# A change to a kernel

A Trainium2 kernel in raw Bass. Each change is traced through the code before it is run; then its result is given, and at the end why.

## The kernel

This version passes the check below. Lines that stand in the diff are not repeated here, as marked.

~~~python
from contextlib import ExitStack
import concourse.bass as bass
import concourse.mybir as mybir
import numpy as np
F32 = mybir.dt.float32
F32R = mybir.dt.float32r
I32 = mybir.dt.int32
ALU = mybir.AluOpType
ACT = mybir.ActivationFunctionType
F, D, P = 32, 64, 128
BATCH, BLK = 2048, 512
# ... lines 12 to 19 stand in the diff
QCH = 16
NCH = NQUAD // QCH
# ... lines 22 to 32 stand in the diff
    i, m = DUOS[d]
    return [pair_index(i, j) if j > i else None for j in (2 * m, 2 * m + 1)]
EMPTY = [d for d in range(NDUO) if halves(d)[0] is None]
def quad_runs(n):
    runs = []
    for c, p in enumerate(h for d in range(4 * n, 4 * n + 4) for h in halves(d)):
        if p is None:
            continue
        if runs and runs[-1][0] + runs[-1][2] == c and runs[-1][1] + runs[-1][2] == p:
            runs[-1][2] += 1
        else:
            runs.append([c, p, 1])
    return [(c * D, p, k) for c, p, k in runs]
def quad_spans(n):
    spans = []
    for c, _, k in quad_runs(n):
        if spans and spans[-1][1] == c:
            spans[-1][1] = c + k * D
        else:
            spans.append([c, c + k * D])
# ... lines 53 to 120 stand in the diff
            def store_z(b, c):
                sp.wait_ge(z_copied, NCH * b + c + 1)
                sp.dma_start(z_dram[b, :, c, :], z_out[:, :]).then_inc(z_stored, 16)
            for n in range(NQUAD):
                if n >= NWRAW:
                    sp.wait_ge(w_ready, n - NWRAW + 1)
# ... lines 127 to 138 stand in the diff
                    lower, upper = halves(d)
                    if lower is None:
                        sp.dma_start(w1_dram[r, c, :].rearrange("(a n) -> a n", n=D), zeros).then_inc(w1_moved, 16)
                        sp.dma_start(w1_dram[r + 1:r + 2, c, :], w_top1[upper:upper + 1, :]).then_inc(w1_moved, 16)
# ... lines 143 to 153 stand in the diff
            nc.gpsimd.memset(pick[:, :], 0.0).then_inc(const_set, 1)
            pool.wait_ge(const_set, 2)
            nc.gpsimd.affine_select(out=ident[:, :], in_=ident[:, :], compare_op=ALU.not_equal, fill=1.0,
                                    base=0, pattern=[[-1, P]], channel_multiplier=1).then_inc(consts, 1)
            pool.wait_ge(consts, 1)
# ... lines 159 to 181 stand in the diff
                body(b)
        @block.scalar
        def _(act):
# ... lines 185 to 250 stand in the diff
                            step = m1 - m0
# ... lines 252 to 389 stand in the diff
                pe.wait_ge(h1_ready, K1 * (b + 1))
                for q in range(K2):
                    n = K2 * b + q
                    if n >= 2:
                        pe.wait_ge(h2_ready, n - 1)
                    for c in range(K1):
                        last = nc.tensor.matmul(h2_ps[:, n % 2, :], w2[:, c, q * P:(q + 1) * P], h1T[:, b % 2, c, :],
                                                start=c == 0, stop=c == K1 - 1)
                    last.then_inc(h2_in_psum, 1)
                pe.wait_ge(h2_ready, K2 * (b + 1))
# ... lines 400 to 433 stand in the diff
    nc = bacc.Bacc("TRN2", target_bir_lowering=False, num_devices=1)
    arrays, tensors = {}, {}
    for name, value in inputs.items():
        a = np.ascontiguousarray(value)
        arrays[f"in_{name}"] = a
        tensors[name] = nc.dram_tensor(f"in_{name}", a.shape, mybir.dt.from_np(a.dtype), kind="ExternalInput").ap()
    tensors["y"] = nc.dram_tensor("out_y", (BATCH, 1), F32, kind="ExternalOutput").ap()
    build(nc, tensors)
    result = run_bass_kernel_spmd(nc, [arrays], core_ids=[0])
    return result.results[0]["out_y"]
~~~

## The check

Each version is built for the chip and then run in the instruction-level simulator with its race detector on. The run must end, and the outputs must be finite and agree with the reference within bounds. A version can fail by a data race, a semaphore race, a deadlock, NaN or inf, wrong values, a read of memory that it has not written, or a refusal by the build. The simulator fills memory that was never written with NaN and refuses most reads of bytes that still belong to an earlier tile.

## Change 1, to the kernel above

~~~diff
--- before.py
+++ after.py
@@ -12,8 +12,10 @@
 NBLK = BATCH // BLK
 TB = BLK // P
 DUO = 2 * D
+NPAIR = F * (F - 1) // 2
+NM = F // 2
 GROUPS = list(range(F - 2, -1, -1))
-DUOS = [(i, m) for i in GROUPS for m in range((i + 1) // 2, F // 2)]
+DUOS = [(i, m) for i in GROUPS for m in sorted(range((i + 1) // 2, NM), reverse=i == 0)]
 NDUO = len(DUOS)
 NUNIT = NDUO // 2
 NQUAD = NDUO // 4
@@ -22,11 +24,15 @@
 NGRP = len(GROUPS)
 FIRST = {i: next(d for d, (g, _) in enumerate(DUOS) if g == i) for i in GROUPS}
 LAST = {i: max(d for d, (g, _) in enumerate(DUOS) if g == i) for i in GROUPS}
-NRAW = 4
+LAST_UNIT = {m: max(d for d, (_, k) in enumerate(DUOS) if k == m) // 2 for m in range(NM)}
+NROWS = 4
 NWRAW = 2
 NPROD = 4
-NLEFT = 2
-LAG = 2
+NLEFT = 3
+NTWICE = 3
+LAG = 4
+W_AHEAD = 3
+W_PART = 4 * QCH
 def pair_index(i, j):
     return i * F - i * (i + 1) // 2 + (j - i - 1)
 def halves(d):
@@ -53,68 +59,136 @@
     return spans
 def z_row(d):
     return d // (4 * QCH), 32 * (d % 4) + 2 * (d // 4 % QCH)
+def twice_slots():
+    slots, place = {}, 0
+    for i in GROUPS:
+        slots[i] = place % NTWICE
+        place += 2 if i in (8, 5) else 1
+    return slots
+SLOT = twice_slots()
+def before_in_ring(slots, order, x):
+    at = order.index(x)
+    for k in range(at - 1, at - 1 - len(order), -1):
+        if slots[order[k]] == slots[x]:
+            return (0 if k >= 0 else -1), order[k]
 def block_steps():
-    steps = [("twin", F // 2 - 1), ("f", F - 2), ("x", F // 2 - 1), ("twin", F // 2 - 2)]
-    n = 0
-    for i in GROUPS:
-        if i > 0:
-            if (i - 1) % 2 == 0:
-                steps.append(("x", (i - 1) // 2))
-            steps.append(("f", i - 1))
-            if (i - 1) % 2 == 0 and i > 1 and i < F - 1:
-                steps.append(("twin", (i - 1) // 2 - 1))
-        for d in range(FIRST[i], LAST[i] + 1):
-            steps.append(("left", d))
-            if d == 4 * n + 3 + LAG:
-                steps.append(("sum", n))
-                n += 1
-    return steps + [("sum", k) for k in range(n, NQUAD)]
+    before = {d: [] for d in range(NDUO)}
+    at = 0
+    for i in GROUPS[2:]:
+        _, user = before_in_ring(SLOT, GROUPS, i)
+        free = FIRST[min(i + 2, F - 2)] if user != i + 2 else FIRST[i + 1]
+        if i % 2 == 1:
+            at_lo = min(at + 4, FIRST[i])
+            before[at_lo].append(("lo", i // 2, 0))
+            free = max(free, min(at_lo + 4, FIRST[i]))
+        at = max(at, free)
+        before[at].append(("f", i, 0))
+        if i % 2 == 0 and i > 0:
+            before[at].append(("x", i // 2 - 1, 0))
+    for at, kind, v in ((4, "x", NM - 1), (6, "lo", NM - 1), (8, "f", F - 2), (8, "x", NM - 2),
+                        (11, "lo", NM - 2), (13, "f", F - 3)):
+        before[FIRST[0] + at].append((kind, v, 1))
+    steps = []
+    for d in range(NDUO):
+        steps += before[d] + [("left", d, 0)]
+        n, rest = divmod(d - 3 - LAG, 4)
+        if rest == 0:
+            steps.append(("sum", n % NQUAD, 0 if n >= 0 else -1))
+    return steps
+PROLOGUE = [("x", NM - 1, 0), ("lo", NM - 1, 0), ("f", F - 2, 0),
+            ("x", NM - 2, 0), ("lo", NM - 2, 0), ("f", F - 3, 0)]
+STEPS = block_steps()
+def steps_of(first, last):
+    steps = [s for s in STEPS if not (first and s[2] < 0) and not (last and s[2] > 0)]
+    if last:
+        steps += [(kind, v, 0) for kind, v, o in STEPS if o < 0]
+    return (PROLOGUE if first else []) + steps
+F_COUNT = {i: F - 1 - i for i in GROUPS}
+X_COUNT = {m: NM - m for m in range(NM)}
 def wait(engine, semaphore, value):
     if not isinstance(value, int) or value > 0:
         engine.wait_ge(semaphore, value)
-STEPS = block_steps()
-F_COUNT = {i: F - 1 - i for i in GROUPS}
-X_COUNT = {m: F // 2 - m for m in range(F // 2)}
-def interactions(nc, ids, tables, w_pair, w_top1, z_dram, w1_dram):
+def over_blocks(engine, body):
+    body(0, True, False)
+    with engine.Fori(1, NBLK - 1) as b:
+        body(b, False, False)
+    body(NBLK - 1, False, True)
+def build(nc, t):
+    H1, H2 = t["W_top2"].shape
+    ND = t["dense_ctx"].shape[1]
+    K1, K2 = H1 // P, H2 // P
+    tables = [t[f"tbl_{f}"] for f in range(F)]
+    w_top1 = t["W_top1"]
+    z_dram = nc.dram_tensor("z_dram", (NBLK, P, NCH, BLK), F32, kind="Internal").ap()
+    w1_dram = nc.dram_tensor("w1_dram", (P, NCH, H1), F32, kind="Internal").ap()
     with ExitStack() as ctx:
         sb = lambda name, shape, dt=F32: ctx.enter_context(nc.sbuf_tensor(name, shape, dt))
         ps = lambda name, shape: ctx.enter_context(nc.psum_tensor(name, shape, F32))
         sem = lambda name: ctx.enter_context(nc.semaphore(name))
-        w_split = sb("w_split", [P, NDUO, DUO], F32R)
+        ident = sb("ident", [P, P])
+        pick = sb("pick", [P, 64])
         w_raw = sb("w_raw", [P, NWRAW, 4 * DUO])
-        xT = sb("xT", [P, F // 2, BLK])
-        x_split = sb("x_split", [P, 2, 2, BLK], F32R)
-        rows = sb("rows", [P, NRAW, TB, 4, D])
+        xT = sb("xT", [P, NM, BLK])
+        x_parts = sb("x_parts", [P, 2, BLK], F32R)
+        x_twice = sb("x_twice", [P, NTWICE, 2, BLK], F32R)
+        rows = sb("rows", [P, NROWS, TB, 2, D])
         prod = sb("prod", [P, NPROD, 2, BLK])
         z_out = sb("z_out", [P, BLK])
         ids_now = sb("ids_now", [P, TB, F], I32)
-        ident = sb("ident", [P, P])
-        pick = sb("pick", [P, 64])
+        with nc.sbuf_tensor("w_split_a", [P, W_PART, DUO], F32R) as w_a, \
+                nc.sbuf_tensor("w_split_b", [P, NDUO - W_PART, DUO], F32R) as w_b:
+            pass
+        w1 = sb("w1", [P, NCH, H1])
+        w2 = sb("w2", [P, K1, H2])
+        w1d = sb("w1d", [ND, H1])
+        w3 = sb("w3", [P, K2])
+        b1 = sb("b1", [P, K1])
+        b2 = sb("b2", [P, K2])
+        dense = sb("dense", [P, BATCH // P, ND])
+        zT = [sb(f"zT{b}", [P, NCH, BLK]) for b in range(NBLK)]
+        h1T = sb("h1T", [P, 2, K1, BLK])
+        h2T = sb("h2T", [P, 2, K2, BLK])
+        denseT = sb("denseT", [ND, BATCH])
+        y_sb = sb("y_sb", [1, BATCH])
+        N_TOP_IN = 7
+        def w_cols(d, a, e):
+            part, d = (w_a, d) if d < W_PART else (w_b, d - W_PART)
+            return part[:, :, :].rearrange("p d c -> p (d c)")[:, DUO * d + a:DUO * d + e]
         left = ps("left", [P, 2 * NLEFT, BLK])
         z_ps = ps("z_ps", [P, BLK])
-        f_ps = ps("f_ps", [P, 2, BLK])
         x_ps = ps("x_ps", [P, BLK])
+        h1_ps, h2_ps, y_ps, d_ps = left[:, 0:2, :], left[:, 2:4, :], left[0:1, 4, :], x_ps[0:ND, :]
         ids_loaded = sem("ids_loaded")
         const_set = sem("const_set")
         consts = sem("consts")
         w_zeroed = sem("w_zeroed")
-        rows_loaded = [sem(f"rows_loaded{r}") for r in range(NRAW)]
+        rows_loaded = [sem(f"rows_loaded{r}") for r in range(NROWS)]
         w_loaded = [sem(f"w_loaded{r}") for r in range(NWRAW)]
         w_hi = sem("w_hi")
         w_ready = sem("w_ready")
         pairs_begun = sem("pairs_begun")
-        twinned = sem("twinned")
-        f_in_psum = sem("f_in_psum")
         x_in_psum = sem("x_in_psum")
-        f_hi = sem("f_hi")
+        x_ready = sem("x_ready")
+        x_hi = sem("x_hi")
+        x_lo = sem("x_lo")
         f_ready = sem("f_ready")
-        x_ready = sem("x_ready")
         left_done = sem("left_done")
         prod_ready = sem("prod_ready")
         sum_done = sem("sum_done")
         z_copied = sem("z_copied")
         z_stored = sem("z_stored")
         w1_moved = sem("w1_moved")
+        top_in = sem("top_in")
+        zT_in = [sem(f"zT_in{b}") for b in range(NBLK)]
+        d_in_psum = sem("d_in_psum")
+        d_ready = sem("d_ready")
+        h1_in_psum = sem("h1_in_psum")
+        h1_ready = sem("h1_ready")
+        h2_in_psum = sem("h2_in_psum")
+        h2_ready = sem("h2_ready")
+        y_in_psum = sem("y_in_psum")
+        y_ready = sem("y_ready")
+        y_out = sem("y_out")
         block = ctx.enter_context(nc.Block())
         @block.sync
         def _(sp):
@@ -127,12 +201,12 @@
                 for c, p, k in quad_runs(n):
                     for half in (0, D):
                         sp.dma_start(w_raw[half:half + D, n % NWRAW, c:c + k * D].rearrange("d (p e) -> d p e", e=D),
-                                     w_pair[p:p + k, :, :].rearrange("p d e -> d p e")).then_inc(w_loaded[n % NWRAW], 16)
+                                     t["L0_rec_W"][p:p + k, :, :].rearrange("p d e -> d p e")).then_inc(w_loaded[n % NWRAW], 16)
                 if n % QCH == 8 and n > QCH:
                     store_z(0, n // QCH - 1)
             store_z(0, NCH - 1)
             sp.wait_ge(w_zeroed, 1)
-            zeros = w_split[0:8, EMPTY[0], 0:D].bitcast(F32)
+            zeros = w_cols(EMPTY[0], 0, D)[0:8, :].bitcast(F32)
             for c in range(NCH):
                 for d in range(4 * QCH * c, 4 * QCH * (c + 1)):
                     _, r = z_row(d)
@@ -143,11 +217,33 @@
                     else:
                         sp.dma_start(w1_dram[r:r + 2, c, :], w_top1[lower:lower + 2, :]).then_inc(w1_moved, 16)
                 store_z(1, c)
-            with sp.Fori(2, NBLK) as b:
+            with sp.Fori(2, NBLK - 1) as b:
                 for c in range(NCH):
                     store_z(b, c)
+            store_z(NBLK - 1, 0)
+            sp.wait_ge(left_done, NDUO * (NBLK - 1) + W_PART)
+            sp.wait_ge(w1_moved, 16 * (NDUO + len(EMPTY)))
+            sp.wait_ge(z_stored, 16 * NCH * (NBLK - 1))
+            sp.dma_start(w1[:, :, :], w1_dram[:, :, :]).then_inc(top_in, 16)
+            sp.dma_start(w2[:, :, :], t["W_top2"].rearrange("(k p) n -> p k n", p=P)).then_inc(top_in, 16)
+            sp.dma_start(w1d[:, :], w_top1[NPAIR:NPAIR + ND, :]).then_inc(top_in, 16)
+            sp.dma_start(dense[:, :, :], t["dense_ctx"].rearrange("(t p) k -> p t k", p=P)).then_inc(top_in, 16)
+            sp.dma_start(b1[:, :], t["b_top1"].rearrange("(k p) -> p k", p=P), allow_slow_non_contiguous=True).then_inc(top_in, 16)
+            sp.dma_start(b2[:, :], t["b_top2"].rearrange("(k p) -> p k", p=P), allow_slow_non_contiguous=True).then_inc(top_in, 16)
+            sp.dma_start(w3[:, :], t["W_top3"].rearrange("(k p) o -> p (k o)", p=P), allow_slow_non_contiguous=True).then_inc(top_in, 16)
+            for b in range(2):
+                sp.dma_start(zT[b][:, :, :], z_dram[b, :, :, :]).then_inc(zT_in[b], 16)
+            for c in range(1, NCH - 1):
+                store_z(NBLK - 1, c)
+            sp.wait_ge(left_done, NDUO * NBLK)
+            for b in range(2, NBLK - 1):
+                sp.dma_start(zT[b][:, :, :], z_dram[b, :, :, :]).then_inc(zT_in[b], 16)
+            store_z(NBLK - 1, NCH - 1)
             sp.wait_ge(z_stored, 16 * NCH * NBLK)
-            sp.wait_ge(w1_moved, 16 * (NDUO + F // 2))
+            sp.dma_start(zT[NBLK - 1][:, :, :], z_dram[NBLK - 1, :, :, :]).then_inc(zT_in[NBLK - 1], 16)
+            sp.wait_ge(y_ready, NBLK)
+            sp.dma_start(t["y"].rearrange("b o -> o b"), y_sb[:, :]).then_inc(y_out, 16)
+            sp.wait_ge(y_out, 16)
         @block.gpsimd
         def _(pool):
             nc.gpsimd.memset(ident[:, :], 0.0).then_inc(const_set, 1)
@@ -159,23 +255,22 @@
             nc.gpsimd.memset(pick[0:D, 30:31], 1.0).then_inc(consts, 1)
             pool.wait_ge(consts, 2)
             nc.gpsimd.memset(pick[D:P, 31:32], 1.0).then_inc(consts, 1)
-            ids_v = ids.rearrange("(t p) f -> p t f", p=P)
+            ids = t["ids"].rearrange("(t p) f -> p t f", p=P)
             def body(b):
-                for r in range(NRAW):
-                    wait(pool, rows_loaded[r], 16 * 2 * TB * (F // 2 // NRAW) * b)
-                pool.dma_start(ids_now[:, :, :], ids_v[:, bass.ds(b * TB, TB), :]).then_inc(ids_loaded, 16)
+                for r in range(NROWS):
+                    wait(pool, rows_loaded[r], 16 * 2 * TB * (NM // NROWS) * b)
+                pool.dma_start(ids_now[:, :, :], ids[:, bass.ds(b * TB, TB), :]).then_inc(ids_loaded, 16)
                 pool.wait_ge(ids_loaded, 16 * b + 16)
-                for s in range(F // 2):
-                    m = F // 2 - 1 - s
-                    r = s % NRAW
-                    before = 2 * (s - NRAW) + 1 if s >= NRAW else 2 * (s - NRAW + F // 2) + 1 - NGRP
-                    wait(pool, f_in_psum, NGRP * b + before)
+                for s in range(NM):
+                    m = NM - 1 - s
+                    r = s % NROWS
+                    wait(pool, x_in_psum, NM * b + s - NROWS + 1)
                     pool.sem_inc(pairs_begun, 1)
                     for f in (2 * m + 1, 2 * m):
-                        for t in range(TB):
+                        for k in range(TB):
                             pool.indirect_dma_start(
-                                rows[:, r, t, 3 * (f % 2), :], None, tables[f],
-                                bass.IndirectOffsetOnAxis(ap=ids_now[:, t, f:f + 1], axis=0),
+                                rows[:, r, k, f % 2, :], None, tables[f],
+                                bass.IndirectOffsetOnAxis(ap=ids_now[:, k, f:f + 1], axis=0),
                             ).then_inc(rows_loaded[r], 16)
             body(0)
             with pool.Fori(1, NBLK) as b:
@@ -185,66 +280,84 @@
             def split_w(n):
                 loads = sum(2 * len(quad_runs(k)) for k in range(n % NWRAW, n + 1, NWRAW))
                 act.wait_ge(w_loaded[n % NWRAW], 16 * loads)
-                flat = w_split[:, 4 * n:4 * n + 4, :].rearrange("p d c -> p (d c)")
                 for a, e in quad_spans(n):
-                    last = nc.scalar.activation(flat[:, a:e], w_raw[:, n % NWRAW, a:e], ACT.Copy)
+                    last = nc.scalar.activation(w_cols(4 * n, a, e), w_raw[:, n % NWRAW, a:e], ACT.Copy)
                 last.then_inc(w_hi, 1)
-            def body(b, with_w):
+            def body(b0, first, final):
                 w_next = 0
-                for kind, v in STEPS:
-                    if with_w and kind == "left" and v % 4 == 0:
-                        while w_next < min(NQUAD, v // 4 + 3):
+                for kind, v, o in steps_of(first, final):
+                    b = b0 + o
+                    if first and kind == "left" and v % 4 == 0:
+                        while w_next < min(NQUAD, v // 4 + W_AHEAD):
                             split_w(w_next)
                             w_next += 1
-                    if kind == "twin":
-                        s = F // 2 - 1 - v
-                        wait(act, rows_loaded[s % NRAW], 16 * 2 * TB * (F // 2 // NRAW * b + s // NRAW + 1))
-                        nc.scalar.activation(rows[:, s % NRAW, :, 1:3, :], rows[:, s % NRAW, :, 0:4:3, :],
-                                             ACT.Copy).then_inc(twinned, 1)
+                    if kind == "x":
+                        wait(act, x_in_psum, NM * b + X_COUNT[v])
+                        wait(act, prod_ready, NUNIT * b - NUNIT + LAST_UNIT[v] + 1)
+                        nc.scalar.activation(xT[:, v, :], x_ps[:, :], ACT.Copy).then_inc(x_ready, 1)
+                        wait(act, f_ready, NGRP * b + F_COUNT.get(2 * v + 2, 0))
+                        nc.scalar.activation(x_parts[:, 0, :], x_ps[:, :], ACT.Copy).then_inc(x_hi, 1)
                     if kind == "f":
-                        wait(act, f_in_psum, NGRP * b + F_COUNT[v])
-                        wait(act, left_done, NDUO * b + (LAST[v + 2] + 1 if v + 2 in LAST else 0))
-                        nc.scalar.activation(x_split[:, v % 2, 0, :], f_ps[:, v % 2, :], ACT.Copy).then_inc(f_hi, 1)
-                    if kind == "x":
-                        wait(act, x_in_psum, F // 2 * b + X_COUNT[v])
-                        wait(act, prod_ready, NUNIT * b)
-                        nc.scalar.activation(xT[:, v, :], x_ps[:, :], ACT.Copy).then_inc(x_ready, 1)
+                        wait(act, x_lo, NM * b + X_COUNT[v // 2])
+                        ob, user = before_in_ring(SLOT, GROUPS, v)
+                        wait(act, left_done, NDUO * (b + ob) + LAST[user] + 1)
+                        parts = x_parts[D * (v % 2):D * (v % 2) + D, :, :]
+                        nc.scalar.activation(x_twice[0:D, SLOT[v], :, :], parts, ACT.Copy)
+                        nc.scalar.activation(x_twice[D:P, SLOT[v], :, :], parts, ACT.Copy).then_inc(f_ready, 1)
                     if kind == "sum" and v % QCH == QCH - 1:
                         c = v // QCH
                         wait(act, sum_done, NQUAD * b + v + 1)
                         wait(act, z_stored, 16 * (NCH * b + c))
                         nc.scalar.activation(z_out[:, :], z_ps[:, :], ACT.Copy).then_inc(z_copied, 1)
-            body(0, True)
-            with act.Fori(1, NBLK) as b:
-                body(b, False)
+            over_blocks(act, body)
+            for b in range(NBLK):
+                act.wait_ge(d_in_psum, b + 1)
+                nc.scalar.activation(denseT[:, b * BLK:(b + 1) * BLK], d_ps, ACT.Copy).then_inc(d_ready, 1)
+            act.wait_ge(top_in, 16 * N_TOP_IN)
+            for b in range(NBLK):
+                for q in range(K1):
+                    act.wait_ge(h1_in_psum, K1 * b + q + 1)
+                    if b >= 2:
+                        act.wait_ge(h2_in_psum, K2 * (b - 1))
+                    nc.scalar.activation(h1T[:, b % 2, q, :], h1_ps[:, (K1 * b + q) % 2, :], ACT.Relu,
+                                         bias=b1[:, q:q + 1]).then_inc(h1_ready, 1)
+                for q in range(K2):
+                    act.wait_ge(h2_in_psum, K2 * b + q + 1)
+                    if b >= 2:
+                        act.wait_ge(y_in_psum, b - 1)
+                    nc.scalar.activation(h2T[:, b % 2, q, :], h2_ps[:, (K2 * b + q) % 2, :], ACT.Relu,
+                                         bias=b2[:, q:q + 1]).then_inc(h2_ready, 1)
+                act.wait_ge(y_in_psum, b + 1)
+                nc.scalar.activation(y_sb[:, b * BLK:(b + 1) * BLK], y_ps, ACT.Copy).then_inc(y_ready, 1)
         @block.vector
         def _(dve):
             for d in EMPTY:
-                last = nc.vector.memset(w_split[:, d, 0:D].bitcast(F32), 0.0)
+                last = nc.vector.memset(w_cols(d, 0, D).bitcast(F32), 0.0)
             last.then_inc(w_zeroed, 1)
             def split_w(n):
                 dve.wait_ge(w_hi, n + 1)
-                flat = w_split[:, 4 * n:4 * n + 4, :].rearrange("p d c -> p (d c)")
                 for a, e in quad_spans(n):
-                    last = nc.vector.tensor_tensor(flat[D:P, a:e], w_raw[D:P, n % NWRAW, a:e], flat[D:P, a:e], ALU.subtract)
+                    cols = w_cols(4 * n, a, e)[D:P, :]
+                    last = nc.vector.tensor_tensor(cols, w_raw[D:P, n % NWRAW, a:e], cols, ALU.subtract)
                 last.then_inc(w_ready, 1)
-            def body(b, with_w):
+            def body(b0, first, final):
                 w_next = 0
-                for kind, v in STEPS:
-                    if with_w and kind == "left" and v % 4 == 0:
-                        while w_next < min(NQUAD, v // 4 + 3):
+                for kind, v, o in steps_of(first, final):
+                    b = b0 + o
+                    if first and kind == "left" and v % 4 == 0:
+                        while w_next < min(NQUAD, v // 4 + W_AHEAD):
                             split_w(w_next)
                             w_next += 1
-                    if kind == "f":
-                        wait(dve, f_hi, NGRP * b + F_COUNT[v])
-                        nc.vector.tensor_tensor(x_split[:, v % 2, 1, :], f_ps[:, v % 2, :], x_split[:, v % 2, 0, :],
-                                                ALU.subtract).then_inc(f_ready, 1)
+                    if kind == "lo":
+                        wait(dve, x_hi, NM * b + X_COUNT[v])
+                        nc.vector.tensor_tensor(x_parts[:, 1, :], x_ps[:, :], x_parts[:, 0, :],
+                                                ALU.subtract).then_inc(x_lo, 1)
                     if kind == "left" and v % 2 == 1:
                         u = v // 2
                         m0, m1 = DUOS[v - 1][1], DUOS[v][1]
                         wait(dve, left_done, NDUO * b + v + 1)
-                        wait(dve, x_ready, F // 2 * b + X_COUNT[min(m0, m1)])
-                        wait(dve, sum_done, NQUAD * b + max(0, (u - NPROD) // 2 + 1))
+                        wait(dve, x_ready, NM * b + X_COUNT[min(m0, m1)])
+                        wait(dve, sum_done, NQUAD * b + (u - NPROD) // 2 + 1)
                         if m0 == m1:
                             other = xT[:, m0:m0 + 1, :].to_broadcast([P, 2, BLK])
                         else:
@@ -252,138 +365,63 @@
                             other = xT[:, m0:m1 + 1:step, :] if step > 0 else xT[:, m0:m1 - 1 if m1 else None:step, :]
                         nc.vector.tensor_tensor(prod[:, u % NPROD, :, :], left[:, 2 * (u % NLEFT):2 * (u % NLEFT) + 2, :],
                                                 other, ALU.mult).then_inc(prod_ready, 1)
-            body(0, True)
-            with dve.Fori(1, NBLK) as b:
-                body(b, False)
+            over_blocks(dve, body)
         @block.tensor
         def _(pe):
             pe.wait_ge(consts, 3)
-            def body(b):
-                for kind, v in STEPS:
-                    if kind in "fx":
-                        m = v // 2 if kind == "f" else v
-                        r = (F // 2 - 1 - m) % NRAW
-                        wait(pe, twinned, F // 2 * b + F // 2 - m)
-                    if kind == "f":
-                        wait(pe, f_ready, NGRP * b + max(0, F_COUNT[v] - 2))
-                        for t in range(TB):
-                            twice = rows[:, r, t, 2 * (v % 2):2 * (v % 2) + 2, :].rearrange("p f d -> p (f d)")
-                            last = nc.tensor.transpose(f_ps[:, v % 2, t * P:(t + 1) * P], twice, ident[:, :])
-                        last.then_inc(f_in_psum, 1)
+            def body(b0, first, final):
+                for kind, v, o in steps_of(first, final):
+                    b = b0 + o
                     if kind == "x":
-                        wait(pe, x_ready, F // 2 * b + X_COUNT[v] - 1)
-                        for t in range(TB):
-                            both = rows[:, r, t, 1:3, :].rearrange("p f d -> p (f d)")
-                            last = nc.tensor.transpose(x_ps[:, t * P:(t + 1) * P], both, ident[:, :])
+                        s = NM - 1 - v
+                        wait(pe, rows_loaded[s % NROWS], 16 * 2 * TB * (NM // NROWS * b + s // NROWS + 1))
+                        wait(pe, x_ready, NM * b + X_COUNT[v] - 1)
+                        wait(pe, x_lo, NM * b + X_COUNT[v] - 1)
+                        for k in range(TB):
+                            both = rows[:, s % NROWS, k, :, :].rearrange("p f d -> p (f d)")
+                            last = nc.tensor.transpose(x_ps[:, k * P:(k + 1) * P], both, ident[:, :])
                         last.then_inc(x_in_psum, 1)
                     if kind == "left":
                         i, u = DUOS[v][0], v // 2
                         if v == FIRST[i]:
                             wait(pe, f_ready, NGRP * b + F_COUNT[i])
-                        if v % 4 == 0:
+                        if first and v % 4 == 0:
                             pe.wait_ge(w_ready, v // 4 + 1)
                         if v % 2 == 0:
-                            wait(pe, prod_ready, NUNIT * b + max(0, u - NLEFT + 1))
+                            ob, user = before_in_ring([k % NLEFT for k in range(NUNIT)], list(range(NUNIT)), u)
+                            wait(pe, prod_ready, NUNIT * (b + ob) + user + 1)
+                        place = 2 * (u % NLEFT) + v % 2
                         for part in range(2):
-                            last = nc.tensor.matmul(left[:, v % (2 * NLEFT), :], w_split[:, v, :],
-                                                    x_split[:, i % 2, part, :], start=part == 0, stop=part == 1)
+                            last = nc.tensor.matmul(left[:, place, :], w_cols(v, 0, DUO),
+                                                    x_twice[:, SLOT[i], part, :], start=part == 0, stop=part == 1)
                         last.then_inc(left_done, 1)
                     if kind == "sum":
                         wait(pe, prod_ready, NUNIT * b + 2 * v + 2)
                         k = v % QCH
                         if k == 0:
                             wait(pe, z_copied, NCH * b + v // QCH)
-                        for t in range(4):
-                            last = nc.tensor.matmul(z_ps[32 * t:32 * t + 32, :], pick[:, 30 - 2 * k:62 - 2 * k],
-                                                    prod[:, (2 * v + t // 2) % NPROD, t % 2, :],
+                        for q in range(4):
+                            last = nc.tensor.matmul(z_ps[32 * q:32 * q + 32, :], pick[:, 30 - 2 * k:62 - 2 * k],
+                                                    prod[:, (2 * v + q // 2) % NPROD, q % 2, :],
                                                     start=k == 0, stop=k == QCH - 1)
                         last.then_inc(sum_done, 1)
-            body(0)
-            with pe.Fori(1, NBLK) as b:
-                body(b)
-def top(nc, z_dram, w1_dram, dense, w_top1, b_top1, w_top2, b_top2, w_top3, y):
-    H1, H2 = w_top2.shape
-    ND = dense.shape[1]
-    K1, K2 = H1 // P, H2 // P
-    NPAIR = w_top1.shape[0] - ND
-    with ExitStack() as ctx:
-        sb = lambda name, shape, dt=F32: ctx.enter_context(nc.sbuf_tensor(name, shape, dt))
-        ps = lambda name, shape: ctx.enter_context(nc.psum_tensor(name, shape, F32))
-        sem = lambda name: ctx.enter_context(nc.semaphore(name))
-        w1 = sb("w1", [P, NCH, H1])
-        w1d = sb("w1d", [ND, H1])
-        w2 = sb("w2", [P, K1, H2])
-        w3 = sb("w3", [P, K2])
-        b1 = sb("b1", [P, K1])
-        b2 = sb("b2", [P, K2])
-        ident2 = sb("ident2", [P, P])
-        zT = sb("zT", [P, NBLK, NCH, BLK])
-        dense_sb = sb("dense_sb", [P, BATCH // P, ND])
-        denseT = sb("denseT", [ND, BATCH])
-        h1T = sb("h1T", [P, 2, K1, BLK])
-        h2T = sb("h2T", [P, 2, K2, BLK])
-        y_sb = sb("y_sb", [1, BATCH])
-        d_ps = ps("d_ps", [ND, BLK])
-        h1_ps = ps("h1_ps", [P, 2, BLK])
-        h2_ps = ps("h2_ps", [P, 2, BLK])
-        y_ps = ps("y_ps", [1, BLK])
-        w_in = sem("w_in")
-        z_in = [sem(f"z_in{b}") for b in range(NBLK)]
-        dense_in = sem("dense_in")
-        id_zero = sem("id_zero")
-        id_set = sem("id_set")
-        d_in_psum = sem("d_in_psum")
-        d_ready = sem("d_ready")
-        h1_in_psum = sem("h1_in_psum")
-        h1_ready = sem("h1_ready")
-        h2_in_psum = sem("h2_in_psum")
-        h2_ready = sem("h2_ready")
-        y_in_psum = sem("y_in_psum")
-        y_ready = sem("y_ready")
-        y_out = sem("y_out")
-        N_W = 6
-        block = ctx.enter_context(nc.Block())
-        @block.sync
-        def _(sp):
-            sp.dma_start(dense_sb[:, :, :], dense.rearrange("(t p) k -> p t k", p=P)).then_inc(dense_in, 16)
-            sp.dma_start(zT[:, 0, :, :], z_dram[0, :, :, :]).then_inc(z_in[0], 16)
-            sp.dma_start(w1[:, :, :], w1_dram[:, :, :]).then_inc(w_in, 16)
-            sp.dma_start(w1d[:, :], w_top1[NPAIR:NPAIR + ND, :]).then_inc(w_in, 16)
-            sp.dma_start(b1[:, :], b_top1.rearrange("(k p) -> p k", p=P), allow_slow_non_contiguous=True).then_inc(w_in, 16)
-            sp.dma_start(b2[:, :], b_top2.rearrange("(k p) -> p k", p=P), allow_slow_non_contiguous=True).then_inc(w_in, 16)
-            sp.dma_start(w3[:, :], w_top3.rearrange("(k p) o -> p (k o)", p=P), allow_slow_non_contiguous=True).then_inc(w_in, 16)
-            sp.dma_start(w2[:, :, :], w_top2.rearrange("(k p) n -> p k n", p=P)).then_inc(w_in, 16)
-            for b in range(1, NBLK):
-                sp.dma_start(zT[:, b, :, :], z_dram[b, :, :, :]).then_inc(z_in[b], 16)
-            sp.wait_ge(y_ready, NBLK)
-            sp.dma_start(y.rearrange("b o -> o b"), y_sb[:, :]).then_inc(y_out, 16)
-            sp.wait_ge(y_out, 16)
-        @block.gpsimd
-        def _(pool):
-            nc.gpsimd.memset(ident2[:, :], 0.0).then_inc(id_zero, 1)
-            pool.wait_ge(id_zero, 1)
-            nc.gpsimd.affine_select(out=ident2[:, :], in_=ident2[:, :], compare_op=ALU.not_equal, fill=1.0,
-                                    base=0, pattern=[[-1, P]], channel_multiplier=1).then_inc(id_set, 1)
-        @block.tensor
-        def _(pe):
-            pe.wait_ge(id_set, 1)
-            pe.wait_ge(dense_in, 16)
+            over_blocks(pe, body)
+            pe.wait_ge(top_in, 16 * N_TOP_IN)
             for b in range(NBLK):
                 if b:
                     pe.wait_ge(d_ready, b)
-                for t in range(TB):
-                    last = nc.tensor.transpose(d_ps[:, t * P:(t + 1) * P], dense_sb[:, TB * b + t, :], ident2[:, :])
+                for k in range(TB):
+                    last = nc.tensor.transpose(d_ps[:, k * P:(k + 1) * P], dense[:, TB * b + k, :], ident[:, :])
                 last.then_inc(d_in_psum, 1)
-            pe.wait_ge(w_in, 16 * N_W)
             pe.wait_ge(d_ready, NBLK)
             for b in range(NBLK):
-                pe.wait_ge(z_in[b], 16)
+                pe.wait_ge(zT_in[b], 16)
                 for q in range(K1):
                     n = K1 * b + q
                     if n >= 2:
                         pe.wait_ge(h1_ready, n - 1)
                     for c in range(NCH):
-                        nc.tensor.matmul(h1_ps[:, n % 2, :], w1[:, c, q * P:(q + 1) * P], zT[:, b, c, :],
+                        nc.tensor.matmul(h1_ps[:, n % 2, :], w1[:, c, q * P:(q + 1) * P], zT[b][:, c, :],
                                          start=c == 0, stop=False)
                     nc.tensor.matmul(h1_ps[:, n % 2, :], w1d[:, q * P:(q + 1) * P], denseT[:, b * BLK:(b + 1) * BLK],
                                      start=False, stop=True).then_inc(h1_in_psum, 1)
@@ -400,34 +438,8 @@
                 if b:
                     pe.wait_ge(y_ready, b)
                 for c in range(K2):
-                    last = nc.tensor.matmul(y_ps[:, :], w3[:, c:c + 1], h2T[:, b % 2, c, :], start=c == 0, stop=c == K2 - 1)
+                    last = nc.tensor.matmul(y_ps, w3[:, c:c + 1], h2T[:, b % 2, c, :], start=c == 0, stop=c == K2 - 1)
                 last.then_inc(y_in_psum, 1)
-        @block.scalar
-        def _(act):
-            for b in range(NBLK):
-                act.wait_ge(d_in_psum, b + 1)
-                nc.scalar.activation(denseT[:, b * BLK:(b + 1) * BLK], d_ps[:, :], ACT.Copy).then_inc(d_ready, 1)
-            act.wait_ge(w_in, 16 * N_W)
-            for b in range(NBLK):
-                for q in range(K1):
-                    act.wait_ge(h1_in_psum, K1 * b + q + 1)
-                    if b >= 2:
-                        act.wait_ge(h2_in_psum, K2 * (b - 1))
-                    nc.scalar.activation(h1T[:, b % 2, q, :], h1_ps[:, (K1 * b + q) % 2, :], ACT.Relu,
-                                         bias=b1[:, q:q + 1]).then_inc(h1_ready, 1)
-                for q in range(K2):
-                    act.wait_ge(h2_in_psum, K2 * b + q + 1)
-                    if b >= 2:
-                        act.wait_ge(y_in_psum, b - 1)
-                    nc.scalar.activation(h2T[:, b % 2, q, :], h2_ps[:, (K2 * b + q) % 2, :], ACT.Relu,
-                                         bias=b2[:, q:q + 1]).then_inc(h2_ready, 1)
-                act.wait_ge(y_in_psum, b + 1)
-                nc.scalar.activation(y_sb[:, b * BLK:(b + 1) * BLK], y_ps[:, :], ACT.Copy).then_inc(y_ready, 1)
-def build(nc, t):
-    z_dram = nc.dram_tensor("z_dram", (NBLK, P, NCH, BLK), F32, kind="Internal").ap()
-    w1_dram = nc.dram_tensor("w1_dram", (P, NCH, t["W_top1"].shape[1]), F32, kind="Internal").ap()
-    interactions(nc, t["ids"], [t[f"tbl_{f}"] for f in range(F)], t["L0_rec_W"], t["W_top1"], z_dram, w1_dram)
-    top(nc, z_dram, w1_dram, t["dense_ctx"], t["W_top1"], t["b_top1"], t["W_top2"], t["b_top2"], t["W_top3"], t["y"])
 def kernel(**inputs):
     import concourse.bacc as bacc
     from concourse.bass_utils import run_bass_kernel_spmd
~~~

### Trace

1. Hunks in order.
 - Constants: group 0 runs m = 15..0; `LAST_UNIT`, `NLEFT = 3`, `NTWICE = 3`, `LAG = 4`, `W_PART = 64`.
 - Schedule: `twice_slots`, `before_in_ring`, a `block_steps` with block offset o, `PROLOGUE`, `steps_of`, `over_blocks`.
 - Allocation: one stack; `w_split` becomes `w_a`/`w_b`, released at once, so the top tensors take their bytes; `x_parts`, `x_twice` and two-wide `rows` replace the twins; PSUM is `left` (6 banks), `z_ps`, `x_ps`, and the top reuses them.
 - Sync: top loads move into the last block.
 - Pool: ring guarded by `x_in_psum`.
 - ACT, DVE, PE: new x/lo/f chain, then the top inline.

2. Sizes. There are 256 duos, 128 units, 64 quads, NGRP = 31, NM = 16. SBUF before the overlay: ident 512, pick 256, w_raw 4096, xT 32768, x_parts 4096, x_twice 12288, rows 8192, prod 16384, z_out 2048, ids 512; sum 81152. With w_a 32768 and w_b 98304 the total is 212224. The old set (w_split 131072, x_split 8192, rows 16384, the rest equal) also gives 212224, under about 208 KiB. PSUM is 6+1+1 = 8 banks.

3. Do early top loads hit live weights? The zeros DMA pairs 8 partitions of 64 with a row of H1, so H1 = 512. H2 and ND come from inputs that are not printed; with 256 and 13, w1 8192 + w2 4096 + w1d 2048 + small 32 + dense 832 = 15200, zT[0] ends at roughly 23,400 and zT[1] at roughly 31,600, inside w_a's 32768. These loads follow `left_done` 768+64, the last read of duo 63 in block 3. The zeros source, duo 0, is also in w_a; `w1_moved` 16*(256+16) closes it, since each of the 16 empty duos issues two DMAs. zT[2] crosses into w_b and waits for `left_done` 1024. denseT, h1T and the rest are written after `d_in_psum`, which follows every left matmul on PE. A larger H2 would break the fit; the printed lines do not fix it.

4. Can `z_stored` 192 be filled by the thirteenth store? Store (3,0) has been issued before that wait. ACT makes its z_out only after `wait(act, z_stored, 16 * (NCH * b + c))` = 192, so store 13 starts after twelve have landed. No mixing of increments. Seven `top_in` DMAs match `N_TOP_IN`, and each zT has its own semaphore.

5. x_twice slots by hand: 30→0, 29→1, 28→2, ..., 8→1, 7→0, 6→1, 5→2, 4→1, 3→2, 2→0, 1→1, 0→2. Previous users: 30 has 2 of the earlier block, 29 has 1, 28 has 0, 27 has 30, 7 has 9, 6 has 8, 5 has 10, 4 has 6, 3 has 5, 2 has 7, 1 has 4, 0 has 3. ACT waits for `LAST[user] + 1` of the right block, and for b = 0 the value for f30, f29 and f28 is not positive and is skipped. The schedule's `free` starts as FIRST[i+1] when the user is i+2, otherwise FIRST[i+2], and for odd i it can only be raised, so it is always after the user's last duo.

6. Do the steps keep f before its first left? FIRST is 0, 1, 2, 4, 6, 9, 12. Before duo 0: f28, x13. Before duo 4: lo13, f27, f26, x12. Before duo 8: lo12; before 9: f25, f24, x11. In general `at` is at most FIRST[i], and each lo lies between its x and its odd f. At the tail, FIRST[0] = 240: x15 before 244, lo15 246, f30 then x14 at 248, lo14 251, f29 253, all for b+1; f0 is placed by 240 or earlier. The prologue gives the same order for block 0. `f_ready` and `x_lo` therefore count in order, and each wait points back in one global order.

7. x_ps and x_parts. PE transposes after `x_ready` and `x_lo` of the preceding pair; ACT reads x_ps twice, then `x_hi` releases DVE's read. Thus readers and writers of that bank never meet. ACT rewrites x_parts hi after `F_COUNT[2v+2]` (v = 14 gives 1, v = 15 gives 31*b), hence after both f copies; DVE's lo write comes after x_hi. The f copy takes half D*(i%2), which is where `rows[..., f % 2, :]` puts that feature, and writes partitions 0 and 64. All bytes of x_twice are written before the left read.

8. xT: could x15 of block b+1 overwrite a value still needed? Reversed group 0 uses m = 15, 14 in unit 120, m = 13 in 121, m = 0 in 127. ACT waits for `NUNIT*b - NUNIT + LAST_UNIT[v] + 1`, i.e. unit 120 before x15, which left 241 has enabled before step 244. Safe. Unit 127 has m0 = 1, m1 = 0: the slice is `1:None:-1`, selecting 1, 0. The earlier schedule never reached the None stop; the builder's handling of it is unseen, though Python slice meaning gives two elements.

9. left ring over a block edge: 128 % 3 = 2. Unit 0 finds user 126, unit 1 finds 127, unit 2 finds 125, each one block back. The waits 128(b-1)+127, 128b, 128(b-1)+126 are right, and place 2*(u%3)+v%2 agrees with DVE's slice.

10. prod and sum. Unit 0 waits for 64b-1 (slot last used by unit 124, quad 62); unit 2 waits for 64b (quad 63). Quad 63 is summed after left 3 of the next block, before unit 2 at left 5. For u = 4, sum 0 follows left 7 and the product is at left 9. The final block appends quad 63 once and retains the one for block 2. z_ps restart at quad 0 after left 7 waits for `z_copied` 4b, issued by ACT at step 3.

11. Pool: gather s waits for `x_in_psum` 16b+s-3, the transpose of s-4 in the same slot; ids_now reloads after every `rows_loaded`. Sync: store (0,3) now waits for block 1, which first needs that store at its own quad 15 copy. In the first phase load 24 needs `w_ready` 23, reached around left 80, after quad 15 at left 67, so store (0,0) does not stall.

12. Top PSUM reuse: left banks follow the final sum, which waited for all 512 products; x_ps was released because PE's group 0 waited for f0, which waited for the last lo. Banks 0–1, 2–3 and 4 are separate. ACT's relu chain keeps its former waits.

13. Weighing: no fault was found. The riskiest access is the early w1/zT[1] load over w_a, closed by `sp.wait_ge(left_done, NDUO * (NBLK - 1) + W_PART)` if H2 is the small size assumed. The next doubts are that size (a race) and the None stop (a build refusal). The forecast is a pass.

Verdict before the run: it passes the check (chance of passing: 84 in 100).

### Result

The version passed the check.

## Why change 1 passed

A near version failed with a data race:

~~~text
RaceCondition: Single-core race (core 0)
WRITE(x_parts) without proper synchronization with prior op READ(x_parts) which is Activation instruction #4, but this WRITE is only synchronized with Activation instructions through #2.
Prior Instruction I-1533 : ACT Activation out=[dt.float32r@x_twice_set+196608:[[3072, 64], [1, 1024]]] in=[dt.float32r@x_parts_set:[[1024, 64], [1, 1024]], 0, 1, 0] func=ActivationFunctionType.Copy  update:S[f_ready]++1
Current Instruction I-1536 : ACT Activation out=[dt.float32r@x_parts_set:[[1024, 128], [1, 512]]] in=[dt.float32@x_ps_set:[[512, 128], [1, 512]], 0, 1, 0] func=ActivationFunctionType.Copy  update:S[x_hi]++1
~~~

From that version to this one:

~~~diff
--- before.py
+++ after.py
@@ -74,16 +74,16 @@
 def block_steps():
     before = {d: [] for d in range(NDUO)}
-    at_x = {}
+    at = 0
     for i in GROUPS[2:]:
         _, user = before_in_ring(SLOT, GROUPS, i)
-        at = FIRST[min(i + 2, F - 2)] if user != i + 2 else FIRST[i + 1]
+        free = FIRST[min(i + 2, F - 2)] if user != i + 2 else FIRST[i + 1]
         if i % 2 == 1:
-            at = max(at, at_x[i // 2] + 8)
-        at = min(at, FIRST[i])
+            at_lo = min(at + 4, FIRST[i])
+            before[at_lo].append(("lo", i // 2, 0))
+            free = max(free, min(at_lo + 4, FIRST[i]))
+        at = max(at, free)
         before[at].append(("f", i, 0))
         if i % 2 == 0 and i > 0:
-            at_x[i // 2 - 1] = at
             before[at].append(("x", i // 2 - 1, 0))
-            before[min(at + 4, FIRST[i - 1])].append(("lo", i // 2 - 1, 0))
     for at, kind, v in ((4, "x", NM - 1), (6, "lo", NM - 1), (8, "f", F - 2), (8, "x", NM - 2),
                         (11, "lo", NM - 2), (13, "f", F - 3)):
@@ -296,4 +296,5 @@
                         wait(act, prod_ready, NUNIT * b - NUNIT + LAST_UNIT[v] + 1)
                         nc.scalar.activation(xT[:, v, :], x_ps[:, :], ACT.Copy).then_inc(x_ready, 1)
+                        wait(act, f_ready, NGRP * b + F_COUNT.get(2 * v + 2, 0))
                         nc.scalar.activation(x_parts[:, 0, :], x_ps[:, :], ACT.Copy).then_inc(x_hi, 1)
                     if kind == "f":
~~~

The easiest place to break is the single high half of `x_parts`. ACT reads it in the "f" copies into `x_twice` and overwrites it at the next "x" step. `wait(act, f_ready, NGRP * b + F_COUNT.get(2 * v + 2, 0))` orders the two: v = 14 waits for count 1 (f30), v = 13 for 3 (f28), and v = 15 for 31*b, the preceding block's f0.

The near version lacks that line. Its message pairs I-1533, the copy into `x_twice` that updates `f_ready`, with I-1536, the write to `x_parts` that updates `x_hi`. Counting ACT's prologue, x15 gives instructions #1 and #2 and f30 gives #3 and #4, so the pair is likely f30's second copy and x14's write. The order reaches only #2 because PE's transpose waits on `x_lo`, which follows `x_hi`.

The deciding rule comes from the message: between two Activation instructions that touch the same bytes, one of them writing, being earlier on the same engine does not count as finished; a wait or an explicit drain must say so. The skill's PSUM page calls ScalarE's queue strict FIFO. Chip harm from the near version: not run.

The near diff's other hunk moves steps after the prologue, where this pair does not lie.

The trace in hindsight. The forecast was right. Step 7 decided it: it names the `F_COUNT[2v+2]` wait, with v = 14 giving 1 and v = 15 giving 31*b. Step 13 ranked the early load over `w_a` as riskiest, while the near run shows the `x_parts` overwrite to be a place that really broke. Step 3 rested on a guess, H2 = 256 and ND = 13; the pass shows no race at the real sizes but does not print them. Step 8's open doubt, the slice with stop None for unit 127, is settled: the builder took it and the values agreed.

To carry over. When a change makes one engine overwrite a single staging buffer that its own earlier instructions read, check for a wait on the semaphore of the last read; a wait that covers only the preceding write does not order the pair.
